# A change to a kernel

A Trainium2 kernel in raw Bass. Each change is traced through the code before it is run; then its result is given, and at the end why.

## The inputs

The reference program's inputs, by name, type and shape:

~~~text
x: float32 [625, 256]
src: int32 [20000]
dst: int32 [20000]
L0_gnn_Wq: float32 [3, 256, 256]
L0_gnn_bq: float32 [3, 256]
L0_gnn_Wk: float32 [3, 256, 256]
L0_gnn_bk: float32 [3, 256]
L0_gnn_Wv: float32 [3, 256, 256]
L0_gnn_bv: float32 [3, 256]
L0_gnn_Ws: float32 [3, 256, 256]
L0_gnn_bs: float32 [3, 256]
L0_gnn_bn_gamma: float32 [2, 256]
L0_gnn_bn_beta: float32 [2, 256]
L0_ffn_Wg: float32 [256, 8]
L0_ffn_bg: float32 [8]
L0_ffn_W1: float32 [8, 256, 1024]
L0_ffn_b1: float32 [8, 1024]
L0_ffn_W2: float32 [8, 1024, 256]
L0_ffn_b2: float32 [8, 256]
L1_gnn_W: float32 [4, 256, 64]
L1_gnn_att: float32 [4, 128]
L1_ffn_Wr: float32 [256, 8]
L1_ffn_br: float32 [8]
L1_ffn_ln_g: float32 [8, 256]
L1_ffn_ln_b: float32 [8, 256]
L1_ffn_W1: float32 [8, 256, 1024]
L1_ffn_b1: float32 [8, 1024]
L1_ffn_W2: float32 [8, 1024, 256]
L1_ffn_b2: float32 [8, 256]
L2_gnn_W: float32 [256, 256]
L2_gnn_att_src: float32 [8, 32]
L2_gnn_att_dst: float32 [8, 32]
L2_gnn_bias: float32 [256]
L2_gnn_ln_w: float32 [256]
L2_gnn_ln_b: float32 [256]
L2_ffn_Wr: float32 [256, 8]
L2_ffn_br: float32 [8]
L2_ffn_W1: float32 [8, 256, 512]
L2_ffn_b1: float32 [8, 512]
L2_ffn_W2: float32 [8, 512, 256]
L2_ffn_b2: float32 [8, 256]
L2_ffn_gamma: float32 [256]
L2_ffn_beta: float32 [256]
L3_gnn_w1: float32 [256, 256]
L3_gnn_b1: float32 [256]
L3_gnn_gamma: float32 [256]
L3_gnn_beta: float32 [256]
L3_gnn_w2: float32 [256, 256]
L3_gnn_b2: float32 [256]
L3_gnn_w_gcn: float32 [256, 256]
L3_gnn_b_gcn: float32 [256]
L3_ffn_router_w: float32 [8, 256]
L3_ffn_w1: float32 [8, 682, 256]
L3_ffn_w2: float32 [8, 256, 682]
L3_ffn_w3: float32 [8, 682, 256]
~~~

## The kernel

This version passes the check below. Parts that the changes do not touch are left out, as marked.

~~~python
from contextlib import ExitStack
import concourse.bass as bass
import concourse.mybir as mybir
F32 = mybir.dt.float32
F16 = mybir.dt.float16
F32R = mybir.dt.float32r
I32 = mybir.dt.int32
U32 = mybir.dt.uint32
ALU = mybir.AluOpType
ACT = mybir.ActivationFunctionType
AX = mybir.AxisListType
N, D, EDGES = 625, 256, 20000
R, T = 125, 5
P, KC = 128, D // 128
SPLITS = [(0, 512), (512, N - 512)]
HALF = 313
# ... lines 17 to 32 left out
V = {}
# ... lines 34 to 48 left out
        self.eng, self.sem, self.base, self.n = eng, sem, 0, 0
    def step(self, ins):
        ins.then_inc(self.sem, 1)
        self.n += 1
    def wait(self):
        self.eng.wait_ge(self.sem, self.base + self.n)
# ... lines 55 to 60 left out
def graph_network(nc, a, out):
    with ExitStack() as ctx:
        def sb(name, shape, dt=F32):
            return ctx.enter_context(nc.sbuf_tensor(name, shape, dt))
        def sem(name):
            return ctx.enter_context(nc.semaphore(name))
# ... lines 67 to 69 left out
        QT = sb("QT", [P, KC, N])
        KT = sb("KT", [P, KC, N])
        VS = sb("VS", [R, T, 2 * D])
        HT = sb("HT", [P, 8, N])
        C = sb("C", [R, T, 2 * HALF])
        LNC = sb("LNC", [R, T, 2 * HALF])
        LNC2 = sb("LNC2", [R, T, 2 * HALF])
        CT = sb("CT", [R, T, N])
        WA = [sb(f"WA{s}", [P, 2 * KC * 682]) for s in range(2)]
# ... lines 79 to 87 left out
        PT = sb("PT", [R, 2, T, R])
        edge_space = PT[:, :, :, :].rearrange("p a t r -> p (a t r)")
# ... lines 90 to 92 left out
        ident = sb("ident", [P, P])
        mean_of = sb("mean_of", [R, R])
        half = sb("half", [P, 8])
        SG = sb("SG", [P, 2, N])
        OHD = SG[0:R, :, :].bitcast(F16).rearrange("p a (b n) -> p (a b) n", n=N)
        OHS = QT[0:R, :, :].rearrange("p c n -> p (c n)")[:, 0:RING * HALF // 2].bitcast(F16)\
            .rearrange("p (b n) -> p b n", n=HALF)
        CI = VS[:, :, 0:HALF].bitcast(I32)
        CF = HT[0:R, 0:T, 0:HALF].bitcast(I32)
        c_space = C[:, :, :].rearrange("p t n -> p (t n)")
# ... lines 103 to 110 stand in the diff
        rden = sb("rden", [R, T, 8])
        ON = SG[0:R, 1, SLOTS:SLOTS + D]
        AB = SG[:, :, :].rearrange("p a n -> p (a n)")[:, 384:384 + KC * R].rearrange("p (c n) -> p c n", n=R)
        AD = sb("AD", [P, KC, 8])
        ED = sb("ED", [R, T, 8])
        EDR = sb("EDR", [R, T, 8])
        ST = sb("ST", [R, T, 6])
        MV = sb("MV", [R, T, 2])
# ... lines 119 to 137 left out
        WT = HT[0:EXPERTS, 7, :].rearrange("p (t r) -> p t r", r=R)
# ... lines 139 to 152 left out
        before = sb("before", [R, R])
# ... lines 154 to 173 left out
        PS = ctx.enter_context(nc.psum_tensor("PS", [P, 8, 512], F32))
        flat = PS[:, :, :].rearrange("p b n -> p (b n)")
        H = [flat[:, 0:1024], flat[:, 1024:2048]]
        H5 = [h.rearrange("p (s n) -> p s n", n=128) for h in H]
        Y = [PS[:, 4, :], PS[:, 5, :]]
        G5 = flat[:, 3072:4096].rearrange("p (s n) -> p s n", n=128)
        G0, G1 = PS[:, 6, :], PS[:, 7, :]
        HB = [PS[:, 0, :], PS[:, 1, :]]
        GB = PS[:, 2, :].rearrange("p (f n) -> p f n", f=KC)
        IB = PS[:, 4, 0:2 * INFO].rearrange("p (b n) -> p b n", b=2)
        YB = PS[:, 3, :]
        OUT = [PS[:, 5 + t // 2, (t % 2) * D:(t % 2 + 1) * D] for t in range(T)]
# ... lines 186 to 210 left out
        turned = sem("turned")
        xt_ready = sem("xt_ready")
        qk_ready = sem("qk_ready")
        qk_done = sem("qk_done")
        vs_ready = sem("vs_ready")
        vs_done = sem("vs_done")
        ab_ready = sem("ab_ready")
        ed_ready = sem("ed_ready")
# ... lines 219 to 224 stand in the diff
        score_ready = sem("score_ready")
        masked = sem("masked")
        negmax = sem("negmax")
        prob = sem("prob")
        prob_turned = sem("prob_turned")
        probT = sem("probT")
        mixed = sem("mixed")
        tile_out = sem("tile_out")
# ... lines 233 to 266 left out
            return vec[:, V[name] + k:V[name] + k + n]
        def row(name, n, k=0):
            return rows[:, W[name] + k:W[name] + k + n]
        def over_tiles(ap, n):
            return ap.unsqueeze(1).broadcast_to([R, T, n])
        LN = {k: i for i, k in enumerate(["l0g", "l0f", "l1g", "l1f", "l1n", "l2g", "l2o", "l2f", "l2p", "l3g", "l3f"])}
        TURN = {k: i for i, k in enumerate(["l0_0", "l0_1", "l0_2", "l0f", "l1g", "l1f", "l2g", "l2f", "l3g", "l3f"])}
        ROUTE = {"l0": 0, "l1": 1, "l2": 2, "l3": 3}
# ... lines 275 to 280 stand in the diff
        W1_COLS = {"l0": 2048 + 8, "l1": 2048 + 12, "l3": 2 * KC * 682}
        W2_COLS = {"l0": 8 * D, "l1": 8 * D, "l3": 6 * D}
        FILLS = {"l0": (0, 0), "l1": (9, 8), "l2": (18, 16), "l3": (19, 17)}
        def pair_of(c, i):
            return i + (c + 1) // 2
        def token_blocks(eng, body, steps=None, per=0):
            for b in range(3):
                body(b, b, 0)
# ... lines 289 to 299 left out
        def _(sp):
# ... lines 301 to 321 left out
            load_blocks("l1", a["l1_w1"], a["l1_w2"])
# ... lines 323 to 333 left out
        def _(pool):
# ... lines 335 to 345 left out
            own.step(pool.memset(ident[:, :], 0.0))
            own.wait()
            pool.affine_select(out=ident[:, :], in_=ident[:, :], compare_op=ALU.not_equal, fill=1.0, base=0,
# ... lines 349 to 360 left out
            pool.affine_select(out=before[:, :], in_=before[:, :], compare_op=ALU.is_gt, fill=0.0, base=0,
                               pattern=[[1, R]], channel_multiplier=-1).then_inc(route_consts, 1)
            pool.memset(ones[:, :], 1.0).then_inc(route_consts, 1)
            def layer_weights(i):
                pool.dma_start(GQK[:, :, :, :], a["l0_wqk"][i]).then_inc(in_graph_w, 16)
                pool.dma_start(GVS[:, :, :], a["l0_wvs"][i]).then_inc(in_graph_w, 16)
            def power(out_, in_, n, wait, value, done):
                pool.wait_ge(wait, value)
# ... lines 369 to 395 stand in the diff
            with pool.Fori(0, LAYERS - 1) as i:
                pool.wait_ge(vs_ready, i * T + T)
                layer_weights(i + 1)
                power(FRS[:, :], FVE[:, :], P, bn_var, i + 1, bn_rstd)
            pool.wait_ge(vs_ready, LAYERS * T)
            pool.dma_start(GQK[:, 0, :, :], a["l1_w"]).then_inc(in_graph_w, 16)
            ln_power("l0f")
            ln_power("l1g")
# ... lines 404 to 413 stand in the diff
            ln_power("l3g")
            power(FRS[:, :], FVE[:, :], P, bn_var, LAYERS, bn_rstd)
            power(dinv[:, :], deg[:, :], R, bn_affine, LAYERS, bn_rstd)
            ln_power("l3f")
        @block.tensor
        def _(pe):
            def turn(src, n, wait, value):
                pe.wait_ge(wait, value)
                for c in range(KC):
                    for t in range(T):
                        last = pe.transpose(H5[c][:, t, 0:R], src[:, t, c * 128:(c + 1) * 128], ident[0:R, 0:R])
# ... lines 425 to 432 left out
            with pe.Fori(0, GROUPS) as g:
                pe.wait_ge(counts_free, g + 1)
                for b in range(GROUP):
                    pe.wait_ge(onehot_ready, g * GROUP + (b + 1))
                    for t in range(T):
                        last = pe.matmul(PS[0:R, t, 0:HALF], OHD[:, b % RING, t * R:(t + 1) * R],
                                         OHS[:, b % RING, :], start=(b == 0), stop=(b == GROUP - 1))
                    last.then_inc(onehot_free, 1)
            pe.wait_ge(count_all, 1)
            pe.wait_ge(consts, 5)
            for t in range(T):
                if t >= 2:
                    pe.wait_ge(ct_copied, t - 1)
                for s in range(T):
# ... lines 447 to 452 stand in the diff
                    t, h = divmod(k, heads)
                    if k >= 2:
                        pe.wait_ge(masked, ubase + (k - 1))
                    r = slice(dh * (h % 2), dh * (h % 2) + dh)
                    for lo, w in SPLITS:
                        last = pe.matmul(H[k % 2][0:R, lo:lo + w], QT[r, h // 2, t * R:(t + 1) * R],
                                         KT[r, h // 2, lo:lo + w], start=True, stop=True)
                    last.then_inc(score_ready, 1)
                def turn_probs(k):
                    pe.wait_ge(prob, ubase + (k + 1))
                    if k >= 1:
                        pe.wait_ge(probT, ubase + k)
                    for s in range(T):
                        last = pe.transpose(G5[0:R, s, 0:R], PR[:, k % 2, s * R:(s + 1) * R], ident[0:R, 0:R])
                    last.then_inc(prob_turned, 1)
                def mix(k):
                    t, h = divmod(k, heads)
                    pe.wait_ge(probT, ubase + (k + 1))
                    if h == 0 and t >= 2:
                        pe.wait_ge(tile_out, tbase + (t - 1))
                    for s in range(T):
                        last = pe.matmul(Y[t % 2][0:R, h * dh:(h + 1) * dh], PT[:, k % 2, s, :],
                                         VS[:, s, h * dh:(h + 1) * dh], start=(s == 0), stop=(s == T - 1))
                    last.then_inc(mixed, 1)
# ... lines 477 to 482 stand in the diff
                        mix(k - 3)
            def l0_layer(i):
                pe.wait_ge(xt_ready, 2 * i + 2)
                pe.wait_ge(in_graph_w, 32 * i + 32)
                for j in range(4):
                    if j >= 2:
                        pe.wait_ge(qk_done, 4 * i + (j - 1))
                    q, m = divmod(j, 2)
# ... lines 491 to 501 left out
                attention(20 * i, T * i, 4, 64, True)
# ... lines 503 to 515 left out
            def experts(s):
# ... lines 517 to 523 left out
                for t in range(T):
                    pe.wait_ge(y_free, T * s + t + 1)
                    for m in range(nh):
                        if t == 0:
                            pe.wait_ge(h_free, nh * s + m + 3)
                        last = pe.matmul(Y[(T * s + t) % 2][0:R, 0:D], HT[:, m, t * R:(t + 1) * R],
                                         WB[s][:, m * D:(m + 1) * D], start=(m == 0), stop=(m == nh - 1))
                    last.then_inc(y_ready, 1)
            def sparse_experts(name):
# ... lines 533 to 545 left out
                if name != "l3":
                    pe.wait_ge(routed, q + 1)
                    for t in range(T):
                        last = pe.transpose(G5[0:EXPERTS, t, 0:R], WD[:, t, :], ident[0:R, 0:R])
# ... lines 550 to 582 left out
                def block_of_tokens(b, c, i):
# ... lines 584 to 610 left out
                    for m, w in enumerate(hid):
# ... lines 612 to 614 left out
                        last = pe.matmul(YB[:, 0:D], HT[0:w, m, 0:SLOTS], WB[s][0:w, m * D:(m + 1) * D],
# ... lines 616 to 623 left out
            def gat(name, n, w, wload, qbase, vbase, esbase):
                heads = HEADS[name]
                dh = D // heads
                pe.wait_ge(xt_ready, 2 * n + 2)
                pe.wait_ge(in_graph_w, wload)
                for t in range(T):
                    if t >= 2:
                        pe.wait_ge(vs_done, vbase + t - 1)
                    for c in range(KC):
                        last = pe.matmul(Y[t % 2][0:R, 0:D], XT[:, c, t * R:(t + 1) * R], w[:, c, :],
                                         start=(c == 0), stop=(c == KC - 1))
                    last.then_inc(vs_ready, 1)
                for m in range(KC):
                    wide(H[m], [w[:, c, m * 128:(m + 1) * 128] for c in range(KC)],
                         [XT[:, c, :] for c in range(KC)], P, qk_ready)
                pe.wait_ge(qk_done, qbase + 2)
                k = {"l1": 0, "l2": 1}[name]
                pe.wait_ge(ab_ready, k + 1)
                for t in range(T):
                    for c in range(KC):
                        last = pe.matmul(G1[0:R, t * 8:t * 8 + heads], QT[:, c, t * R:(t + 1) * R],
                                         AD[:, c, 0:heads], start=(c == 0), stop=(c == KC - 1))
                last.then_inc(ed_ready, 1)
                per = P // dh
                for h in range(heads):
                    if h >= 2:
                        pe.wait_ge(es_done, esbase + h - 1)
                    r = slice(dh * (h % per), dh * (h % per) + dh)
                    wide(H[h % 2], [AB[r, h // per, :]], [QT[r, h // per, :]], R, es_ready)
                pe.wait_ge(vs_done, vbase + T)
                attention(UNITS[name], TILES[name], heads, dh, False)
            turn(Z, TURN["l1g"], ln_out, LN["l1g"] + 1)
            gat("l1", TURN["l1g"], GQK[:, 0, :, :], 112, 12, 15, 0)
            turn(Z, TURN["l1f"], ln_out, LN["l1f"] + 1)
            route(1, TURN["l1f"])
            sparse_experts("l1")
            turn(Z, TURN["l2g"], ln_out, LN["l2g"] + 1)
            gat("l2", TURN["l2g"], GQK[:, 1, :, :], 144, 14, 20, 4)
            turn(Z, TURN["l2f"], ln_out, LN["l2f"] + 1)
            route(2, TURN["l2f"])
            pe.wait_ge(logits_sb, 1)
# ... lines 665 to 670 left out
            for t in range(T):
                last = pe.transpose(G5[0:EXPERTS, t, 0:R], WD[:, t, :], ident[0:R, 0:R])
# ... lines 673 to 684 left out
            pe.wait_ge(es_done, 12 + 2)
# ... lines 686 to 689 left out
            for t in range(T):
                if t >= 2:
                    pe.wait_ge(vs_done, 25 + t - 1)
                for c in range(KC):
                    last = pe.matmul(Y[t % 2][0:R, 0:D], QT[:, c, t * R:(t + 1) * R], GVS[:, c, 0:D],
# ... lines 695 to 697 left out
            for t in range(T):
# ... lines 699 to 703 left out
                last.then_inc(mixed, 1)
# ... lines 705 to 708 left out
        def _(act):
# ... lines 710 to 712 left out
            own.step(act.activation(bq8[:, :], vcol("bq", 0, 6), ACT.Copy, scale=0.125))
            for k, L in enumerate([LNC, LNC2]):
# ... lines 715 to 717 left out
                act.wait_ge(count_turned, t + 1)
                act.activation(CT[:, :, t * R:(t + 1) * R], H5[t % 2][0:R, 0:T, 0:R], ACT.Copy).then_inc(ct_copied, 1)
            def turned_in(n, dst):
                for c in range(KC):
                    act.wait_ge(turned, 2 * n + (c + 1))
                    act.activation(dst[:, c, :].rearrange("p (t r) -> p t r", r=R), H5[c][:, 0:T, 0:R], ACT.Copy)\
                       .then_inc(xt_ready, 1)
            def normal_relu(n, dst, done):
# ... lines 726 to 732 stand in the diff
                    act.wait_ge(negmax, ubase + (k + 1))
                    if k >= 2:
                        act.wait_ge(prob_turned, ubase + (k - 1))
                    act.activation(PR[:, k % 2, :], SM[:, k % 2, :], ACT.Exp, bias=nmx[:, k % 2:k % 2 + 1],
                                   accum_out=den[:, t, h:h + 1]).then_inc(prob, 1)
                def copy(k):
                    act.wait_ge(prob_turned, ubase + (k + 1))
                    if k >= 2:
# ... lines 741 to 753 stand in the diff
                    q, m = divmod(j, 2)
                    act.wait_ge(qk_ready, 4 * i + (j + 1))
                    if q == 0:
                        act.activation(QT[:, m, :], H[j % 2][:, 0:N], ACT.Identity,
                                       bias=bq8[:, bass.ds(2 * i + m, 1)], scale=0.125).then_inc(qk_done, 1)
                    else:
                        act.activation(KT[:, m, :], H[j % 2][:, 0:N], ACT.Identity,
                                       bias=vec[:, bass.ds(2 * i + (V["bk"] + m), 1)]).then_inc(qk_done, 1)
                attention(20 * i, T * i, 4)
# ... lines 763 to 775 left out
            def sparse_experts(name):
                q, jobs, jbase = STAGE[name], JOBS[name], JBASE[name]
                def block_of_tokens(b, c, i):
# ... lines 779 to 781 left out
                    if name == "l1":
                        act.wait_ge(in_WA[s], 16 * i + 16 * (FILLS[name][s] + c // 2 + 1))
                    for f in range(KC):
                        src = GB[:, f, (1 - s) * SLOTS:(2 - s) * SLOTS]
                        if name == "l1":
                            last = act.activation(XB[:, s, f, :], src, ACT.Identity,
                                                  bias=WA[s][:, 2058 + f:2059 + f], scale=WA[s][:, 2056 + f:2057 + f])
# ... lines 789 to 793 left out
                    for j in range(jobs):
# ... lines 795 to 801 left out
                        else:
                            for k in range(2):
                                m = 2 * j + k
                                last = act.activation(HT[:, m, 0:SLOTS], HB[j % 2][:, k * SLOTS:(k + 1) * SLOTS],
                                                      ACT.Gelu, bias=WA[s][:, 2048 + m:2049 + m])
# ... lines 807 to 811 left out
            def gat(name, n, qbase, esbase):
                turned_in(n, XT)
                for m in range(KC):
                    act.wait_ge(qk_ready, qbase + m + 1)
                    act.activation(QT[:, m, :], H[m][:, 0:N], ACT.Copy).then_inc(qk_done, 1)
                for h in range(HEADS[name]):
                    act.wait_ge(es_ready, esbase + h + 1)
                    act.activation(HT[0:R, h, :], H[h % 2][0:R, 0:N], ACT.Copy).then_inc(es_done, 1)
# ... lines 820 to 831 stand in the diff
            turned_in(TURN["l1f"], XT)
            route(1)
            sparse_experts("l1")
            gat("l2", TURN["l2g"], 14, 4)
            turned_in(TURN["l2f"], XT)
            for j in range(2):
                act.wait_ge(route_arg, 3 + j)
                act.activation(LE[:, 0, :], LX[:, 0, :], ACT.Exp, accum_out=ZS[:, 0:1]).then_inc(route_exp, 1)
# ... lines 840 to 842 left out
            for s in range(2):
                for m in range(len(HID2)):
                    act.wait_ge(h_ready, len(HID2) * s + m + 1)
                    act.activation(HT[:, m, :], H[m % 2][:, 0:N], ACT.Gelu, bias=B1S[:, s, m:m + 1]).then_inc(h_free, 1)
            turned_in(TURN["l3g"], XT)
            for m in range(KC):
                act.wait_ge(qk_ready, 16 + m + 1)
                act.activation(QT[:, m, :], H[m][:, 0:N], ACT.Identity, bias=vcol("l3_b1", m)).then_inc(qk_done, 1)
            act.wait_ge(bn_affine, LAYERS + 1)
            for m in range(KC):
                act.activation(KT[:, m, :], QT[:, m, :], ACT.Relu, bias=FBI[:, m:m + 1], scale=FSC[:, m:m + 1])\
                   .then_inc(es_done, 1)
            for m in range(KC):
                act.wait_ge(qk_ready, 18 + m + 1)
                act.activation(QT[:, m, :], H[m][:, 0:N], ACT.Identity, bias=vcol("l3_b2", m)).then_inc(qk_done, 1)
# ... lines 858 to 862 left out
        def _(dve):
# ... lines 864 to 873 left out
            own.step(v.scalar_tensor_tensor(src_lo, src_field, -float(HALF), src_f, ALU.mult, ALU.add))
            own.step(v.tensor_scalar(src_val, src_field, float(2 ** FIELD - 1), 1.0, ALU.mult, ALU.add))
# ... lines 876 to 878 left out
            def normalise(name, src, dst):
# ... lines 880 to 887 left out
                for t in range(T):
                    last = v.tensor_scalar(dst[:, t, :], src[:, t, :], MV[:, t, 0:1], RS[:, t:t + 1],
                                           ALU.subtract, ALU.mult)
# ... lines 891 to 893 left out
            with dve.Fori(0, GROUPS) as g:
                own.enter(g, 4)
                for b in range(GROUP):
                    dve.wait_ge(onehot_free, g * GROUP + (b + 1))
                    v.tensor_scalar(OHD[:, b % RING, :], iota_n[0:R, 0:N], dst_f[:, bass.ds(g * GROUP + b, 1)], None,
                                    ALU.is_equal)
                    v.tensor_scalar(OHS[:, b % RING, :], iota_n[0:R, 0:HALF], src_lo[:, bass.ds(g * GROUP + b, 1)],
                                    src_val[:, bass.ds(g * GROUP + b, 1)], ALU.is_equal, ALU.mult)\
                     .then_inc(onehot_ready, 1)
                dve.wait_ge(onehot_free, g * GROUP + (GROUP + RING))
                v.tensor_copy(CI, PS[0:R, 0:T, 0:HALF]).then_inc(counts_free, 1)
# ... lines 905 to 915 left out
            v.tensor_scalar(LNC[:, :, :], C[:, :, :], 1.0, None, ALU.max).then_inc(count_all, 1)
            dve.wait_ge(count_all, 1)
            own.step(v.tensor_copy(LNC2[:, :, :], C[:, :, :]))
            own.wait()
            for t in range(T):
                diag = slice(t * R, (t + 1) * R)
                own.step(v.tensor_tensor(LNC2[:, t, diag], C[:, t, diag], ident[0:R, 0:R], ALU.add))
            own.wait()
            M1 = HT[0:R, :, :].rearrange("p a b -> p (a b)")[:, 0:T * 2 * HALF].rearrange("p (t n) -> p t n", t=T)
            v.engine_nop().then_inc(lnc_in, 1)
            own.step(v.tensor_scalar(M1, LNC2[:, :, :], 0.0, NEVER, ALU.is_equal, ALU.mult))
            own.wait()
            v.tensor_scalar(LNC2[:, :, :], LNC2[:, :, :], 1.0, None, ALU.max).then_inc(lnc_in, 1)
            dve.wait_ge(lnc_ln, 2)
            own.step(v.tensor_tensor(LNC2[:, :, :], LNC2[:, :, :], M1, ALU.add))
            own.wait()
            own.step(v.tensor_scalar(M1, C[:, :, :], 0.0, NEVER, ALU.is_equal, ALU.mult))
            own.wait()
            own.step(v.tensor_tensor(LNC[:, :, :], LNC[:, :, :], M1, ALU.add))
# ... lines 935 to 941 stand in the diff
                    dve.wait_ge(mixed, ubase + heads * (t + 1))
                    own.step(v.tensor_scalar(rden[:, t, 0:heads], den[:, t, 0:heads], 1e-30, None, ALU.max))
                    own.wait()
                    own.step(v.reciprocal(rden[:, t, 0:heads], rden[:, t, 0:heads]))
                    own.wait()
                    own.step(v.tensor_tensor(
                        ON.rearrange("p (h d) -> p h d", h=heads),
                        Y[t % 2][0:R, 0:D].rearrange("p (h d) -> p h d", h=heads),
# ... lines 950 to 960 stand in the diff
                        sc = scores(k, t, h)
                        if k >= 2:
                            dve.wait_ge(prob, ubase + (k - 1))
                        take_waits()
                        v.tensor_tensor_reduce(SM[:, k % 2, :], sc, lnc[:, t, 0:N], 1.0, FLOOR, ALU.add, ALU.max,
                                               mx[:, k % 2:k % 2 + 1]).then_inc(masked, 1)
# ... lines 967 to 974 stand in the diff
                for t in range(T):
                    dve.wait_ge(vs_ready, T * i + (t + 1))
                    v.tensor_tensor(VS[:, t, :], Y[t % 2][0:R, :], rows[:, bass.ds(512 * i + W["bvs"], 512)], ALU.add)\
                     .then_inc(vs_done, 1)
                dve.wait_ge(vs_done, T * i + T)
                def scores(k, t, h):
                    dve.wait_ge(score_ready, 20 * i + (k + 1))
                    return H[k % 2][0:R, 0:N]
                def finish(t):
                    v.tensor_tensor(Z[:, t, :], ON, VS[:, t, D:2 * D], ALU.add).then_inc(tile_out, 1)
                attention(20 * i, T * i, 4, LNC, scores, finish)
            def affine(gamma, beta, count):
# ... lines 987 to 993 left out
                own.step(v.tensor_tensor(FSC[:, :], gamma, FRS[:, :], ALU.mult))
                own.wait()
                own.step(v.tensor_tensor(FBI[:, :], FMV[:, :, 0], FSC[:, :], ALU.mult))
# ... lines 997 to 1020 left out
            def dense_weights():
                own.step(v.tensor_copy(IF[:, :, :], I8[:, :, 0:2]))
                own.wait()
                for j, dst in enumerate([OH0, WD]):
                    own.step(v.tensor_tensor(OHK[:, :, j, :], iota8[:, :, :],
                                             IF[:, :, j].unsqueeze(2).broadcast_to([R, T, EXPERTS]), ALU.is_equal))
                    own.wait()
                    own.step(v.tensor_tensor(dst[:, :, :], OHK[:, :, j, :],
                                             TW[:, :, j].unsqueeze(2).broadcast_to([R, T, EXPERTS]), ALU.mult))
                    own.wait()
                v.tensor_tensor(WD[:, :, :], WD[:, :, :], OH0[:, :, :], ALU.add).then_inc(routed, 1)
            def route(k, bias):
                dve.wait_ge(logits, k + 1)
                lg = G1[0:R, 0:T * EXPERTS].rearrange("p (t e) -> p t e", t=T)
                if bias is None:
                    own.step(v.tensor_copy(LG[:, :, :], lg))
                else:
                    own.step(v.tensor_tensor(LG[:, :, :], lg, over_tiles(bias, EXPERTS), ALU.add))
                own.wait()
                top_two(k, range(T))
                if k == 3:
# ... lines 1042 to 1049 left out
                    own.step(v.tensor_scalar(ZS[:, :], ZS[:, :], 1e-9, None, ALU.mult))
# ... lines 1051 to 1056 left out
                    own.step(v.tensor_tensor(TW[:, :, :], M8[:, :, 0:2],
                                             E2[:, :].unsqueeze(2).broadcast_to([R, T, 2]), ALU.mult))
                else:
# ... lines 1060 to 1065 left out
                    own.step(v.tensor_tensor(TW[:, :, 1], TW[:, :, 0], E2[:, :], ALU.mult))
# ... lines 1067 to 1069 left out
            def combine(s, acc, weight):
                for t in range(T):
# ... lines 1072 to 1074 left out
                    v.scalar_tensor_tensor(acc[:, t, :], Y[idx % 2][0:R, 0:D], weight,
                                           acc[:, t, :], ALU.mult, ALU.add).then_inc(y_free, 1)
# ... lines 1077 to 1080 left out
            def place_blocks(name):
# ... lines 1082 to 1110 left out
                own.step(v.tensor_tensor(EOH[:, :, :], iota_e[:, :].unsqueeze(1).broadcast_to([P, BL, EXPERTS]),
                                         EOB[:, :].unsqueeze(2).broadcast_to([P, BL, EXPERTS]), ALU.is_equal))
                own.wait()
                v.engine_nop().then_inc(blocks_known, 1)
                own.step(v.tensor_scalar(BASE[:, :], BASE[:, :], float(SLOTS), None, ALU.mult))
# ... lines 1116 to 1118 left out
                for k in range(2):
                    own.step(v.tensor_tensor(OH0[:, :, :], OHK[:, :, k, :], RK[:, :, :], ALU.mult))
# ... lines 1121 to 1128 left out
                own.step(v.tensor_scalar(past, at, float(SLOTS), -1.0e6, ALU.is_ge, ALU.mult))
# ... lines 1130 to 1134 left out
            def sparse_experts(name, source):
                q, jobs, jbase = STAGE[name], JOBS[name], JBASE[name]
                place_blocks(name)
                if name != "l3":
                    dve.wait_ge(wt_ready, q + 1)
                    v.tensor_copy(WT[:, :, :], G5[0:EXPERTS, 0:T, 0:R]).then_inc(wt_done, 1)
# ... lines 1141 to 1145 left out
                def permutation(b, k):
                    for t in range(T):
                        last = v.tensor_scalar(PM[:, t, k * SLOTS:(k + 1) * SLOTS], iota_s[0:R, :],
                                               slot_of[:, bass.ds(b, 1), t:t + 1].rearrange("p a t -> p (a t)"),
                                               None, ALU.is_equal)
                    return last
                def weighted(b, col):
                    dve.wait_ge(yb_ready, b + (TOKEN_BLOCKS * q + 1))
                    own.wait()
                    own.step(v.tensor_scalar(YS, YB[:, 0:D], WSL[:, col:col + 1], None, ALU.mult))
# ... lines 1156 to 1160 left out
                def block_of_tokens(b, c, i):
# ... lines 1162 to 1165 left out
                    if c == 0 or c % 2 == 1:
# ... lines 1167 to 1177 left out
                        own.step(v.tensor_tensor(
                            TW8[:, subs[0]:2, :].rearrange("p b (h e) -> p b h e", h=2),
                            TI[:, subs[0]:2, 0:2 * EXPERTS].rearrange("p b (h e) -> p b h e", h=2),
                            EOH[:, bass.ds(b, n), :].unsqueeze(2).broadcast_to([P, n, 2, EXPERTS]), ALU.mult))
# ... lines 1182 to 1188 left out
                    if name == "l3":
                        for j in range(jobs):
                            w = HID3[j]
                            dve.wait_ge(gate_done, jobs * b + (j + 1))
                            v.tensor_tensor(HT[0:w, j, 0:SLOTS], HB[j % 2][0:w, SLOTS:2 * SLOTS],
                                            SG[0:w, j % 2, 0:SLOTS], ALU.mult).then_inc(hidden, 1)
# ... lines 1195 to 1197 left out
                    v.tensor_scalar(SS[:, :], iota_n[:, 0:N], TI[:, 1 - c % 2, INFO - 1:INFO], None, ALU.is_equal)\
                     .then_inc(info_done, 1)
                    if last_block:
                        weighted(b, 1)
                token_blocks(dve, block_of_tokens, own, 7)
                dve.wait_ge(scattered, TOKEN_BLOCKS * (q + 1))
                for t in range(T):
                    own.step(v.tensor_tensor(X[:, t, :], X[:, t, :], OUT[t][0:R, :], ALU.add))
                own.wait()
# ... lines 1207 to 1214 stand in the diff
                own.step(v.tensor_copy(AB[:, :, :], vcol(name + "_as", 0, 2).unsqueeze(2).broadcast_to([P, KC, R])))
                own.wait()
                for h in range(heads):
                    r = slice(dh * (h % per), dh * (h % per) + dh)
                    c = h // per
                    last = v.tensor_copy(AD[r, c, h:h + 1], vec[r, V[name + "_ad"] + c:V[name + "_ad"] + c + 1])
                last.then_inc(ab_ready, 1)
                for t in range(T):
                    dve.wait_ge(vs_ready, vbase + t + 1)
                    v.tensor_copy(VS[:, t, 0:D], Y[t % 2][0:R, 0:D]).then_inc(vs_done, 1)
                k, gbase = {"l1": (0, 0), "l2": (1, T * HEADS["l1"])}[name]
                dve.wait_ge(ed_ready, k + 1)
                own.step(v.tensor_copy(ED[:, :, 0:heads],
                                       G1[0:R, 0:T * 8].rearrange("p (t e) -> p t e", t=T)[:, :, 0:heads]))
                own.wait()
                v.tensor_scalar(EDR[:, :, 0:heads], ED[:, :, 0:heads], 1.0 - slope, None, ALU.mult)\
                 .then_inc(ed_done, 1)
                dve.wait_ge(ed_done, k + 1)
# ... lines 1233 to 1257 stand in the diff
            normalise("l1n", Z, VS[:, :, 0:D])
            route(1, row("br1", 8))
            dve.wait_ge(ln_out, LN["l1n"] + 1)
            sparse_experts("l1", VS[:, :, 0:D])
            normalise("l2g", X, Z)
            def add_bias_and_input(t):
# ... lines 1264 to 1270 stand in the diff
                own.step(v.tensor_tensor(Z[:, :, :], Z[:, :, :], over_tiles(scale, D), ALU.mult))
                own.wait()
                own.step(v.tensor_tensor(Z[:, :, :], Z[:, :, :], over_tiles(shift, D), ALU.add))
                own.wait()
                own.step(v.tensor_tensor(X[:, :, :], X[:, :, :], Z[:, :, :], ALU.add))
                own.wait()
            normalise("l2o", Z, Z)
            affine_add(row("ln_w", D), row("ln_b", D), "l2o")
# ... lines 1279 to 1285 left out
            def softmax_row(n):
# ... lines 1287 to 1292 left out
                own.step(v.tensor_scalar(one, LE[:, 0, :], ZS[:, 1:2], None, ALU.mult))
# ... lines 1294 to 1296 left out
            own.step(v.tensor_scalar(load, one, float(N), None, ALU.mult))
            own.wait()
            own.step(v.tensor_scalar(load, load, 98.0, 1.0 / 98.0, ALU.max, ALU.mult))
# ... lines 1300 to 1302 left out
            own.step(v.tensor_tensor(one, one, cap, ALU.mult))
# ... lines 1304 to 1314 left out
            own.step(v.tensor_tensor(TW[:, 0, 1:2], TW[:, 0, 0:1], E2[:, 0:1], ALU.mult))
# ... lines 1316 to 1326 left out
            v.tensor_copy(WT[:, :, :], G5[0:EXPERTS, 0:T, 0:R]).then_inc(wt_done, 1)
# ... lines 1328 to 1339 left out
            for c in range(KC):
                dve.wait_ge(qk_done, 16 + c + 1)
                own.step(v.bn_stats(FST[:, c, 0, :], QT[:, c, 0:500]))
                own.step(v.bn_stats(FST[:, c, 1, :], QT[:, c, 500:N]))
            affine(vcol("l3_g", 0, 2), vcol("l3_b", 0, 2), LAYERS - 1)
            dve.wait_ge(bn_rstd, LAYERS + 1)
            for t in range(T):
                dve.wait_ge(vs_ready, 25 + t + 1)
                v.tensor_scalar(VS[:, t, 0:D], Y[t % 2][0:R, 0:D], dinv[:, t:t + 1], None, ALU.mult).then_inc(vs_done, 1)
            dve.wait_ge(vs_done, 25 + T)
            for t in range(T):
                dve.wait_ge(mixed, 120 + t + 1)
# ... lines 1352 to 1354 left out
                own.step(v.scalar_tensor_tensor(ON, ON, dinv[:, t:t + 1], row("b_gcn", D), ALU.mult, ALU.add))
# ... lines 1356 to 1362 left out
def kernel(**inp):
# ... lines 1364 to 1372 left out
    def pad_rows(w, n):
        full = np.zeros(w.shape[:-2] + (n, w.shape[-1]), w.dtype)
# ... lines 1375 to 1401 left out
    for s in ("0", "1", "2"):
        for w, name in (("W1", "w1"), ("W2", "w2")):
            A[f"l{s}_{name}"] = chunks(i[f"L{s}_ffn_{w}"]).reshape(EXPERTS, P, -1)
# ... lines 1405 to 1423 left out
~~~

## The check

Each version is built for the chip and then run in the instruction-level simulator with its race detector on. The run must end, and the outputs must be finite and agree with the reference within bounds. A version can fail by a data race, a semaphore race, a deadlock, NaN or inf, wrong values, a read of memory that it has not written, or a refusal by the build. The simulator fills memory that was never written with NaN and refuses most reads of bytes that still belong to an earlier tile. The race detector takes semaphore waits and drains, with what follows from them, as order. Queue order serves between TensorE's matmuls and transposes, except in the row-tile case below; on another engine it does not order a compute instruction's write after an earlier compute instruction's read, whatever the distance. It also counts as data races, when nothing orders them, two engines on one PSUM bank and 32-partition quadrant, reads included; two matmuls from different row tiles of one tiling mode into one bank and quadrant; and two Pool instructions in which different Q7 cores both read or both write the same 16 partitions, the cores being counted from each operand's start partition. A wait on an engine's compute instruction covers its earlier compute instructions. Most reads of SBUF or PSUM bytes last written under another tensor's name are refused, padding included.

## Change 1, to the kernel above

~~~diff
--- before.py
+++ after.py
@@ -103,8 +103,8 @@
         SM, PR = [c_space[:, k * 2 * N:(k + 1) * 2 * N].rearrange("p (a n) -> p a n", a=2) for k in range(2)]
         SC = [KT[0:R, 0, :], KT[0:R, 1, :]]
         SLOPED = [XT[0:R, 0, :], XT[0:R, 1, :]]
-        RELU = [QT[0:R, 0, :], QT[0:R, 1, :]]
-        ZERO = QT[0:R, 0, :]
+        RELU = QT[0:R, 0, :]
+        ZERO = [QT[0:R, 0, :], QT[0:R, 1, :]]
         mx = sb("mx", [R, 2])
         nmx = sb("nmx", [R, 2])
         den = sb("den", [R, T, 8])
@@ -219,6 +219,8 @@
         es_ready = sem("es_ready")
         es_done = sem("es_done")
         ed_done = sem("ed_done")
+        sloped = sem("sloped")
+        zeros = sem("zeros")
         maxed = sem("maxed")
         relued = sem("relued")
         leaky_done = sem("leaky_done")
@@ -275,6 +277,7 @@
         UNITS = {"l1": 60, "l2": 80}
         TILES = {"l1": 15, "l2": 20}
         HEADS = {"l1": 4, "l2": 8}
+        SLOPE = {"l1": 0.01, "l2": 0.2}
         STAGE = {"l0": 0, "l1": 1, "l3": 2}
         JOBS = {"l0": 4, "l1": 4, "l3": 6}
         JBASE = {"l0": 0, "l1": 4 * TOKEN_BLOCKS, "l3": 8 * TOKEN_BLOCKS}
@@ -369,27 +372,33 @@
                 nc.gpsimd.tensor_tensor(out_, in_, half[0:n, 0:in_.shape[1]], ALU.pow).then_inc(done, 1)
             def ln_power(name):
                 power(RS[:, 0:T], VE[:, 0:T], R, ln_var, LN[name] + 1, ln_rstd)
-            def zeros_replaced():
-                for k in range(T * HEADS["l1"]):
-                    pool.wait_ge(maxed, k + 1)
-                    own.step(nc.gpsimd.tensor_scalar(ZERO, SC[k % 2], 0.0, -1000.0, ALU.is_equal, ALU.mult))
-                    own.wait()
-                    nc.gpsimd.tensor_tensor(SC[k % 2], SC[k % 2], ZERO, ALU.add).then_inc(leaky_done, 1)
-                    pool.wait_ge(leaky_done, k + 1)
-            def two_parts(ubase):
+            def slope_of(name, k):
+                t, h = divmod(k, HEADS[name])
+                return nc.gpsimd.tensor_scalar(SLOPED[k % 2], HT[0:R, h, :], ED[:, t, h:h + 1], SLOPE[name],
+                                               ALU.add, ALU.mult)
+            def zeros_added():
+                units = UNITS["l2"] - UNITS["l1"]
+                pool.wait_ge(ed_done, 1)
+                pool.wait_ge(es_done, 4)
+                slope_of("l1", 0).then_inc(sloped, 1)
+                for k in range(units):
+                    if k + 1 < units:
+                        if k >= 1:
+                            pool.wait_ge(maxed, k)
+                        slope_of("l1", k + 1).then_inc(sloped, 1)
+                    pool.wait_ge(zeros, k + 1)
+                    nc.gpsimd.tensor_tensor(SC[k % 2], SC[k % 2], ZERO[k % 2], ALU.add).then_inc(leaky_done, 1)
+            def two_parts():
                 pool.wait_ge(ed_done, 2)
                 pool.wait_ge(es_done, 12)
-                for k in range(T * HEADS["l2"]):
-                    t, h = divmod(k, HEADS["l2"])
-                    own.step(nc.gpsimd.tensor_scalar(SLOPED[k % 2], HT[0:R, h, :], ED[:, t, h:h + 1], 0.2,
-                                                     ALU.add, ALU.mult))
-                    own.wait()
-                    pool.wait_ge(relued, k + 1)
+                for k in range(1, T * HEADS["l2"], 2):
+                    own.step(slope_of("l2", k))
+                    own.wait()
+                    pool.wait_ge(relued, k // 2 + 1)
                     if k >= 2:
-                        pool.wait_ge(masked, ubase + (k - 1))
-                    nc.gpsimd.tensor_tensor(SC[k % 2], RELU[k % 2], SLOPED[k % 2], ALU.add)\
-                      .then_inc(leaky_done, 1)
-                    pool.wait_ge(leaky_done, T * HEADS["l1"] + k + 1)
+                        pool.wait_ge(masked, UNITS["l2"] + (k - 1))
+                    nc.gpsimd.tensor_tensor(SC[1], RELU, SLOPED[1], ALU.add).then_inc(leaky_done, 1)
+                    pool.wait_ge(leaky_done, T * HEADS["l1"] + k // 2 + 1)
             layer_weights(0)
             pool.wait_ge(consts, 5)
             ln_power("l0g")
@@ -404,10 +413,10 @@
             pool.wait_ge(qk_ready, 4 * LAYERS + 2)
             pool.dma_start(GQK[:, 1, :, :], a["l2_w"]).then_inc(in_graph_w, 16)
             pool.dma_start(GVS[:, :, 0:D], a["l3_wg"]).then_inc(in_graph_w, 16)
-            zeros_replaced()
+            zeros_added()
             for name in ["l1f", "l1n", "l2g"]:
                 ln_power(name)
-            two_parts(UNITS["l2"])
+            two_parts()
             for name in ["l2o", "l2f", "l2p"]:
                 ln_power(name)
             pool.dma_start(GQK[:, :, :, :], a["l3_w"]).then_inc(in_graph_w, 16)
@@ -447,6 +456,9 @@
                     last = pe.transpose(H5[t % 2][0:R, s, 0:R], C[:, t, s * R:(s + 1) * R], ident[0:R, 0:R])
                 last.then_inc(count_turned, 1)
             pe.wait_ge(ct_copied, T)
+            def keep_warm(bank, n):
+                for _ in range(n):
+                    pe.matmul(bank, ident[:, :], ident[:, :], start=True, stop=True)
             def attention(ubase, tbase, heads, dh, scored):
                 units = T * heads
                 def score(k):
@@ -477,6 +489,8 @@
                 for k in range(units + 3):
                     if scored and k < units:
                         score(k)
+                    if k <= 2 or not scored:
+                        keep_warm(PS[:, 4, 256:384] if scored else PS[:, 0, 0:128], 6 if k <= 2 else 1)
                     if 2 <= k <= units + 1:
                         turn_probs(k - 2)
                     if k >= 3:
@@ -726,7 +740,7 @@
                 for c in range(KC):
                     act.activation(dst[:, c, :].rearrange("p (t r) -> p t r", r=R), H5[c][:, 0:T, 0:R], ACT.Relu,
                                    bias=FBI[:, c:c + 1], scale=FSC[:, c:c + 1]).then_inc(done, 1)
-            def attention(ubase, tbase, heads, relu=None, copies=True):
+            def attention(ubase, tbase, heads, relu=None):
                 units = T * heads
                 def exps(k):
                     t, h = divmod(k, heads)
@@ -741,13 +755,13 @@
                         act.wait_ge(mixed, ubase + (k - 1))
                     act.activation(PT[:, k % 2, :, :], G5[0:R, 0:T, 0:R], ACT.Copy).then_inc(probT, 1)
                 if relu:
-                    relu(0)
+                    relu(1)
                 for k in range(units + 2):
-                    if relu and k + 1 < units:
-                        relu(k + 1)
+                    if relu and k % 2 == 0 and k + 3 < units:
+                        relu(k + 3)
                     if k < units:
                         exps(k)
-                    if copies and k >= 2:
+                    if k >= 2:
                         copy(k - 2)
             def l0_layer(i):
                 for j in range(4):
@@ -820,12 +834,12 @@
                 def relu(k):
                     t, h = divmod(k, HEADS[name])
                     if k >= 2:
-                        act.wait_ge(leaky_done, T * HEADS["l1"] + (k - 1))
-                    act.activation(RELU[k % 2], HT[0:R, h, :], ACT.Relu, bias=EDR[:, t, h:h + 1], scale=0.8)\
+                        act.wait_ge(leaky_done, T * HEADS["l1"] + k // 2)
+                    act.activation(RELU, HT[0:R, h, :], ACT.Relu, bias=EDR[:, t, h:h + 1], scale=1.0 - SLOPE["l2"])\
                        .then_inc(relued, 1)
                 if name == "l2":
                     act.wait_ge(ed_done, 2)
-                    attention(UNITS[name], TILES[name], HEADS[name], relu, False)
+                    attention(UNITS[name], TILES[name], HEADS[name], relu)
                 else:
                     attention(UNITS[name], TILES[name], HEADS[name])
             gat("l1", TURN["l1g"], 12, 0)
@@ -935,7 +949,7 @@
             own.wait()
             def take_waits():
                 v.sem_inc(waits_taken, 1)
-            def attention(ubase, tbase, heads, lnc, scores, finish, copies=False):
+            def attention(ubase, tbase, heads, lnc, scores, finish):
                 units = T * heads
                 dh = D // heads
                 def tile(t):
@@ -950,11 +964,6 @@
                         rden[:, t, 0:heads].unsqueeze(2).broadcast_to([R, heads, dh]), ALU.mult))
                     own.wait()
                     finish(t)
-                def copy(k):
-                    dve.wait_ge(prob_turned, ubase + (k + 1))
-                    if k >= 2:
-                        dve.wait_ge(mixed, ubase + (k - 1))
-                    v.tensor_copy(PT[:, k % 2, :, :], G5[0:R, 0:T, 0:R]).then_inc(probT, 1)
                 for k in range(units + 4):
                     if k < units:
                         t, h = divmod(k, heads)
@@ -967,8 +976,6 @@
                         dve.wait_ge(masked, ubase + (k + 1))
                         v.tensor_scalar(nmx[:, k % 2:k % 2 + 1], mx[:, k % 2:k % 2 + 1], -1.0, None, ALU.mult)\
                          .then_inc(negmax, 1)
-                    if copies and 2 <= k < units + 2:
-                        copy(k - 2)
                     if k - 3 >= heads and (k - 3) % heads == 0:
                         tile((k - 3) // heads - 1)
             def l0_layer(i):
@@ -1207,8 +1214,8 @@
             normalise("l0f", X, Z)
             route(0, row("bg", 8))
             sparse_experts("l0", Z[:, :, :])
-            def gat(name, slope, lnc, vbase, finish):
-                heads = HEADS[name]
+            def gat(name, lnc, vbase, finish):
+                heads, slope = HEADS[name], SLOPE[name]
                 dh = D // heads
                 per = P // dh
                 own.step(v.memset(AD[:, :, :], 0.0))
@@ -1233,25 +1240,39 @@
                 dve.wait_ge(es_done, {"l1": 4, "l2": 12}[name])
                 def leaky(k):
                     t, h = divmod(k, heads)
-                    own.step(v.tensor_scalar(SLOPED[0], HT[0:R, h, :], ED[:, t, h:h + 1], slope, ALU.add, ALU.mult))
-                    own.wait()
                     if k >= 2:
-                        dve.wait_ge(masked, UNITS["l1"] + (k - 1))
-                    v.scalar_tensor_tensor(SC[k % 2], HT[0:R, h, :], ED[:, t, h:h + 1], SLOPED[0],
+                        dve.wait_ge(masked, UNITS[name] + (k - 1))
+                    if name == "l1":
+                        dve.wait_ge(sloped, k + 1)
+                    else:
+                        own.step(v.tensor_scalar(SLOPED[0], HT[0:R, h, :], ED[:, t, h:h + 1], slope, ALU.add, ALU.mult))
+                        own.wait()
+                    if name == "l1":
+                        if k >= 2:
+                            dve.wait_ge(leaky_done, k - 1)
+                    v.scalar_tensor_tensor(SC[k % 2], HT[0:R, h, :], ED[:, t, h:h + 1], SLOPED[k % 2],
                                            ALU.add, ALU.max).then_inc(maxed, 1)
-                    dve.wait_ge(maxed, k + 1)
+                    dve.wait_ge(maxed, k + 1 if name == "l1" else T * HEADS["l1"] + k // 2 + 1)
+                    if name == "l1":
+                        v.tensor_scalar(ZERO[k % 2], SC[k % 2], 0.0, -1000.0, ALU.is_equal, ALU.mult)\
+                         .then_inc(zeros, 1)
                 if name == "l1":
                     leaky(0)
                 def scores(k, t, h):
-                    if name == "l1" and k + 1 < T * heads:
-                        leaky(k + 1)
-                    dve.wait_ge(leaky_done, gbase + (k + 1))
+                    if name == "l1":
+                        if k + 1 < T * heads:
+                            leaky(k + 1)
+                        dve.wait_ge(leaky_done, k + 1)
+                    elif k % 2 == 0:
+                        leaky(k)
+                    else:
+                        dve.wait_ge(leaky_done, gbase + (k // 2 + 1))
                     return SC[k % 2]
-                attention(UNITS[name], TILES[name], heads, lnc, scores, finish, name == "l2")
+                attention(UNITS[name], TILES[name], heads, lnc, scores, finish)
             normalise("l1g", X, Z)
             def add_to_x(t):
                 v.tensor_tensor(X[:, t, :], X[:, t, :], ON, ALU.add).then_inc(tile_out, 1)
-            gat("l1", 0.01, LNC, 15, add_to_x)
+            gat("l1", LNC, 15, add_to_x)
             dve.wait_ge(tile_out, 20)
             normalise("l1f", X, Z)
             dve.wait_ge(ln_out, LN["l1f"] + 1)
@@ -1264,7 +1285,7 @@
                 own.step(v.tensor_tensor(ON, ON, row("bias2", D), ALU.add))
                 own.wait()
                 v.tensor_tensor(Z[:, t, :], Z[:, t, :], ON, ALU.add).then_inc(tile_out, 1)
-            gat("l2", 0.2, LNC2, 20, add_bias_and_input)
+            gat("l2", LNC2, 20, add_bias_and_input)
             dve.wait_ge(tile_out, 25)
             def affine_add(scale, shift, name):
                 dve.wait_ge(ln_out, LN[name] + 1)
~~~

### Trace

1. Hunks in order.
- 103: `RELU` becomes one half of QT; `ZERO` becomes a pair on QT[0:R, 0] and QT[0:R, 1].
- 219: new semaphores `sloped`, `zeros`. 275: `SLOPE` table.
- 369, 404: Pool gets `slope_of`, `zeros_added` (l1: SLOPED, SC, ZERO; maxed, zeros, leaky_done) and an odd-unit `two_parts` (l2: relued, masked, leaky_done).
- 447, 477: TensorE gets `keep_warm`, which writes PS bank 4 columns 256:384 (scored) or bank 0 columns 0:128 (not scored), on 128 partitions, with no semaphore.
- 726, 741: ACT attention issues `relu` for odd units and always does the `copy`.
- 820: relu uses single RELU and counts leaky_done by k // 2.
- 935 to 967: the DVE `copy` into PT is removed.
- 1207 to 1264: DVE `leaky` serves l1 in full and the even units of l2; the calls lose slope and copies.

2. l1 handshake, first trips. Pool waits ed_done 1 and es_done 4, then writes SLOPED[0] (sloped 1). At k=0 it writes SLOPED[1] (sloped 2) and waits zeros 1. DVE `leaky(0)` waits sloped 1, writes SC[0] (maxed 1), waits maxed 1, writes ZERO[0] (zeros 1). Pool adds into SC[0], leaky_done 1. DVE `scores(0)` runs `leaky(1)` (sloped 2, maxed 2, zeros 2), then waits leaky_done 1. Next `leaky(2)` waits masked 61, which DVE gave at k=0, then sloped 3; Pool gives that after maxed 1. No cycle appears.

3. Does a slot get overwritten while still read in l1? SLOPED[(k+1)%2] was read by DVE's op k-1; `pool.wait_ge(maxed, k)` covers it. ZERO[k%2] was read by Pool's add k-2; `dve.wait_ge(leaky_done, k - 1)` covers it. SC[k%2] was read by the masked op k-2, covered by the masked wait. At the last k=19 Pool skips slope 20 and waits zeros 20, which `leaky(19)`, called in `scores(18)`, gives. ZERO lies on QT, which TensorE read for `es` and `ed`; DVE's `es_done` 4 and `ed_ready` waits stand before it. Closed.

4. l2 handshake. ACT does relu(1) (relued 1), then at k=0 relu(3), which waits leaky_done 21 before exps(0). Does that starve? Pool k=1 needs ed_done, es_done 12 and relued 1 only, writes SC[1] and gives 21. Then relued is 2 and exps(0) runs. At k=2 relu(5) waits leaky_done 22, which is Pool's k=3: it needs masked 82, units 0 and 1 on DVE, whose prob waits start only at k=2. Middle trip k=4: relu(7) waits 23, Pool k=5 wants masked 84, DVE unit 3 wants prob of unit 1, already issued by ACT. No deadlock. The last relu is 39 at k=36, and the Pool loop ends at k=39; leaky_done reaches 40 in both counts.

5. l2 data. DVE even units use SLOPED[0] and SC[0]; `maxed` 20 + k//2 + 1 is waited before either slot's reuse. Pool odd units use SLOPED[1], SC[1]; its leaky_done wait precedes the next slope. RELU is rewritten only after leaky_done 20 + k//2: for k=3 that is 21, the add of k=1. ACT writes RELU after its own ed_done 2. Closed.

6. The removed DVE copy leaves probT to ACT in l2. ACT's copy keeps the prob_turned and mixed waits and increments probT once per unit, so TensorE's count to ubase + k + 1 still holds.

7. `keep_warm` operands: `ident` is [P, P] fp32 in SBUF, output [128, 128] fp32 within one bank; legal. Written by Pool and awaited through `pe.wait_ge(consts, 5)`.

8. Scored use, bank 4. Bank 4 is Y[0]. The k <= 2 matmuls precede `mix(0)`, so no partial sum loses its bits within the unit group. DVE reads Y[0] for the t=4 V tile; the TensorE lines between the projections and `attention(20 * i, ...)` are left out, so whether vs_done is awaited there cannot be seen. Nothing is concluded from this.

9. Unscored use, bank 0, which is the first half of H[0]. Who last uses H[0] before the l1 attention? TensorE in `gat`: `if h >= 2: pe.wait_ge(es_done, esbase + h - 1)` and `wide(H[h % 2], ...)`. With heads = 4, esbase = 0: h=0 writes H[0]; h=1 writes H[1]; h=2 waits es_done 1 and writes H[0]; h=3 waits es_done 2 and writes H[1]. ACT reads each with `act.activation(HT[0:R, h, :], H[h % 2][0:R, 0:N], ACT.Copy).then_inc(es_done, 1)`; the h=2 read covers bank 0 and part of bank 1 and gives es_done 3.

10. Is es_done 3 awaited by TensorE before the first `keep_warm`? After h=3 the next lines are `pe.wait_ge(vs_done, vbase + T)` and `attention(UNITS[name], ...)`, adjacent. vs_done comes from DVE's VS copies, which wait only on vs_ready and precede DVE's wait on es_done; it says nothing of ACT's h=2 read. In attention, scored is False, so at k=0 no score is issued and `keep_warm(PS[:, 0, 0:128], 6)` runs at once. The first wait there that follows ACT, `pe.wait_ge(prob, ...)` in `turn_probs(0)`, comes at k=2, after 18 such matmuls.

11. So TensorE writes bank 0, all four quadrants, with no order after ACT's read of H[0] for head 2. It is a write after read on columns 0:128, rows 0:125, and also a PSUM bank conflict: the Trainium skill's PSUM page says TensorE writing and ScalarE reading one bank and quadrant together is a collision the chip does not arbitrate. TensorE's h=3 work does not order it: h=3 waits only es_done 2. In l2 the same holds with h=6: es_done 4 + 7 is not awaited before attention.

12. Later bank-0 matmuls inside unscored attention: after k=2 the prob wait implies ACT passed all es copies, and nothing else reads H[0] during the unscored phase until later stages, so the fault is confined to the start.

13. Weighing: the l1 and l2 score pipelines balance and their slots are covered. The uncovered place is the `keep_warm` into bank 0 against ACT's copy of head 2 out of H[0]; no semaphore path orders it, so a detector working from waits should report it irrespective of timing, and before any wrong value is compared. The bank 4 use in l0 is unresolved but would fail in the same class. The forecast is a data race.

Verdict before the run: it fails with a data race (chance of passing: 5 in 100).

### Result

The version failed with a data race.

~~~text
PsumBankConflict: PSUM bank conflict (core 0): Activation READ(PS) and the earlier PE WRITE(PS) both use PSUM bank 0, partitions 0-31, and nothing orders them: the earlier instruction is PE instruction #2654 and engine Activation is only synchronized with PE instructions through #2644.
Prior Instruction I-2707 :  PE Matmult out=[dt.float32@PS_set:[[4096, 128], [1, 128]]] in=[dt.float32@ident_set:[[128, 128], [1, 128]], dt.float32@ident_set:[[128, 128], [1, 128]]] start_tensor_calc=True stop_tensor_calc=True tile_size=(128, 128) tile_position=(0, 0) 
Current Instruction I-5611 : ACT Activation wait:S[es_ready]>=3 out=[dt.float32@HT_set+1250:[[5000, 125], [1, 625]]] in=[dt.float32@PS_set:[[4096, 125], [1, 625]], 0, 1, 0] func=ActivationFunctionType.Copy  update:S[es_done]++1
~~~

## Trying a fix

Steps 9 to 11 found this: `es_ready` >= 3 marks ACT I-5611 as the head-2 copy of `H[0]`, and PE I-2707 is a `keep_warm` matmul into bank 0. TensorE needs `es_done` at esbase + heads before attention, in l1 and l2 alike.

~~~diff
--- before.py
+++ after.py
@@ -666,4 +666,5 @@
                     wide(H[h % 2], [AB[r, h // per, :]], [QT[r, h // per, :]], R, es_ready)
                 pe.wait_ge(vs_done, vbase + T)
+                pe.wait_ge(es_done, esbase + heads)
                 attention(UNITS[name], TILES[name], heads, dh, False)
             turn(Z, TURN["l1g"], ln_out, LN["l1g"] + 1)
~~~

The wait asks for 4 in l1 and 12 in l2, exactly what ACT's copies reach. ACT needs only `es_ready`, all of which TensorE has issued by then, so no cycle arises. Bank 0 then has no outside reader during unscored attention. The bank 4 use in l0 likely rests on a left-out `vs_done` wait, since `mix` reads `VS`. The remaining risk is a hidden fault in the rewritten l1 and l2 handshakes, whose slots trace as covered. Chance of passing: 87 in 100.

The patched version passed the check.

The passing run confirms that the wait removes the reported conflict and that no further fault shows in the simulator; the patched version was not run on a chip. It cures the fault and keeps the warm-up. It gives up the overlap with ACT's last head copies: count esbase + heads - 1 would clear bank 0, and the last head's copy reads only `H[1]`. The same line mends l2. The forecast guessed at a left-out `vs_done` wait for bank 4.

## Why change 1 failed

The rule is that a TensorE write to a PSUM bank and 32-partition quadrant must be ordered against every other engine's access there, and after any earlier read that still needs the old data; it comes from the check and from the PSUM page of the Trainium skill. Before the change nothing in unscored attention wrote bank 0, and its first TensorE work stood behind `prob`. By that page a chip is harmed too: an overlap raises `PSUM_COLLISION` and corrupts reads, and an early write replaces 128 columns with identity products (not run).

The trace in hindsight. The forecast of a data race was right, and steps 9 to 11 decided it. Step 11's second instance, l2 head 6, is likely the same fault: its read gives `es_done` 11, while TensorE's head 7 waits only for 10. The patched version covers it by the wait for 12. Step 8 left bank 4 open; the patched version keeps that warm-up, so the check raises no objection there, though the protecting line stays unseen. The passing run likewise leaves the handshakes of steps 2 to 6 standing in the simulator.

To carry over. When dummy matmuls are added to a PSUM bank to keep TensorE busy, find the last access by each other engine to that bank and its quadrants on every path into them, and check that TensorE's waits, directly or through another engine, order the matmuls after it. The wait that TensorE's own buffer reuse needed may cover only an earlier access.
